# A change to a kernel

A Trainium2 kernel in raw Bass. Each change is traced through the code before it is run; then its result is given, and at the end why.

## The inputs

From the reference program:

~~~python
kernel_name = 'mk_gnn_resnorm_d2_gnn_r8_6a9ec3'
~~~

The reference program's inputs, by name, type and shape:

~~~text
x: float32 [6250, 128]
src: int32 [100000]
dst: int32 [100000]
edge_attr_2: float32 [100000, 2]
edge_attr_8: float32 [100000, 8]
L0_gnn_Wq: float32 [128, 128]
L0_gnn_bq: float32 [128]
L0_gnn_Wk: float32 [128, 128]
L0_gnn_bk: float32 [128]
L0_gnn_Wv: float32 [128, 128]
L0_gnn_bv: float32 [128]
L0_gnn_Wo: float32 [128, 128]
L0_gnn_bo: float32 [128]
L1_gnn_eW1: float32 [258, 128]
L1_gnn_eb1: float32 [128]
L1_gnn_eW2: float32 [128, 128]
L1_gnn_eb2: float32 [128]
L1_gnn_nW1: float32 [256, 128]
L1_gnn_nb1: float32 [128]
L1_gnn_nW2: float32 [128, 128]
L1_gnn_nb2: float32 [128]
~~~

## The kernel

This version passes the check below. Parts that the changes do not touch are left out, as marked.

~~~python
from contextlib import ExitStack
import concourse.bass as bass
from concourse import mybir
ALU = mybir.AluOpType
ACT = mybir.ActivationFunctionType
AX_X = mybir.AxisListType.X
F32 = mybir.dt.float32
BF16 = mybir.dt.bfloat16
I32 = mybir.dt.int32
P = 128
N = 6250
E = 100000
F = 128
H = 8
D = F // H
NW = -(-N // P)
NP = NW * P
# ... lines 18 to 20 left out
G = 4
NT = -(-(E // P + NW) // (2 * G)) * 2 * G
# ... lines 23 to 25 left out
C_ATTR, C_DST, C_SL, C_ID = 8, 10, 11, 12
# ... lines 27 to 42 left out
def semaphores(nc, stack, names):
    return [stack.enter_context(nc.semaphore(n)) for n in names.split()]
# ... lines 45 to 48 left out
    def enter_context(self, context):
        got = super().enter_context(context)
        self.taken.append(got)
        return got
def wait_count(eng, sem, count):
    if not isinstance(count, int) or count > 0:
        eng.wait_ge(sem, count)
def constants(c):
    nc, k = c.nc, c.stack
    sb = lambda n, s, d: k.enter_context(nc.sbuf_tensor(n, s, d))
    c.iota = sb("iota", [P, P], F32)
    c.iotab = sb("iota_by_tile", [P, P, PG], BF16)
    c.ident = sb("ident", [P, P], F32)
    c.identb = sb("identb", [P, P], BF16)
    c.tri = sb("tri", [P, P], BF16)
    c.ones = sb("ones", [P, P], BF16)
# ... lines 65 to 70 left out
    (s_set, s_lane) = semaphores(nc, c.sems, "const_set lane_number")
# ... lines 72 to 99 left out
            def _(act):
                act.wait_ge(s_lane, 2)
                act.activation(c.mark[:, :], lf[:, :], ACT.Exp, scale=-MARK)
                act.activation(c.unmark[:, :], lf[:, :], ACT.Exp, scale=MARK)
# ... lines 104 to 117 left out
        def _(pool):
            pool.memset(e.ids["src"][tail, LASTE:ET], NW * P).then_inc(s_def, 1)
            pool.memset(e.ids["dst"][tail, LASTE:ET], 0).then_inc(s_def, 1)
            pool.memset(e.attr[tail, LASTE * 2:ET * 2], 0.0).then_inc(e.s_tail, 1)
            pool.memset(e.mask[tail, LASTE * H:ET * H], 0.0).then_inc(e.s_tail, 1)
            pool.wait_ge(s_def, 2)
            pool.wait_ge(e.s_tail, 2)
            pool.memset(c.rfill[:, :, :], 0.0).then_inc(s_zero, 1)
            pool.wait_ge(s_zero, 1)
            pool.memset(c.rfill[:, :, C_SL:C_ID + 1], -1.0).then_inc(s_zero, 1)
            pool.memset(c.fill[:, :], 0.0).then_inc(e.s_tail, 1)
            pool.memset(e.rec[:, :, C_ID + 1:R], 0.0).then_inc(s_rcopy, 1)
        @block.sync
        def _(sp):
            sp.wait_ge(s_def, 2)
            for s in SIDES:
                for to, given in edge_parts(e.ids[s], a[s], 1):
                    sp.dma_start(to, given).then_inc(s_ids, 16)
            sp.wait_ge(e.s_tail, 2)
            for buf, name, n in ((e.attr, "edge_attr_2", 2), (e.mask, "edge_attr_8", H)):
                for to, given in edge_parts(buf, a[name].rearrange("e c -> (e c)"), n):
                    sp.dma_start(to, given).then_inc(e.s_in, 16)
            sp.wait_ge(s_zero, 2)
        @block.vector
        def _(dve):
            dve.wait_ge(s_ids, 64)
            dve.tensor_scalar(e.tmpi[:, :], e.ids["src"][:, :], 7, None, ALU.arith_shift_right).then_inc(s_win, 1)
            dve.wait_ge(s_win, 1)
            dve.tensor_copy(e.hi[:, :], e.tmpi[:, :]).then_inc(s_win, 1)
            dve.wait_ge(s_win, 2)
            dve.tensor_scalar(e.tmpi[:, :], e.ids["src"][:, :], P - 1, None, ALU.bitwise_and).then_inc(s_lane, 1)
            dve.wait_ge(s_lane, 1)
            dve.tensor_copy(e.lane[:, :], e.tmpi[:, :]).then_inc(s_lane, 1)
            dve.tensor_copy(e.rec[:, :, C_SL], e.tmpi[:, :]).then_inc(s_lane, 1)
        @block.scalar
        def _(act):
            act.wait_ge(s_ids, 64)
            act.activation(e.rec[:, :, C_ID], e.ids["src"][:, :], ACT.Copy).then_inc(s_rcopy, 1)
            act.activation(e.rec[:, :, C_DST], e.ids["dst"][:, :], ACT.Copy).then_inc(s_rcopy, 1)
# ... lines 157 to 165 left out
def each_pair(eng, step, lead=0, lag=0):
# ... lines 167 to 179 left out
def count_nodes(c, e):
    nc = c.nc
    s_win, s_lane, s_mm, s_step, s_turn, s_past, s_row, s_cnt, s_pre = semaphores(
        nc, c.sems, "count_windows count_lanes counted base_step ends_turned tile_past tile_windows "
        "node_counts nodes_before")
    s_z, s_f, s_io, s_rec = semaphores(nc, c.sems, "zero_set float_masks tile_iota record_attrs")
    with ExitStack() as t:
        sb = lambda n, s, d: t.enter_context(nc.sbuf_tensor(n, s, d))
# ... lines 188 to 209 left out
            def _(sp):
                for j in range(NT // RF):
                    sp.dma_start(c.rec_dram[:, j * RF * R:(j + 1) * RF * R],
                                 c.rfill[:, :, :].rearrange("p t r -> p (t r)")).then_inc(c.s_rfill, 16)
            @block.gpsimd
            def _(pool):
                pool.memset(zero[:, :], 0.0).then_inc(s_z, 1)
                pool.memset(endc[:, :], 1e9).then_inc(s_z, 1)
                pool.iota(tii[:, :], pattern=[[1, CT], [CT, CHUNKS]], base=0, channel_multiplier=0).then_inc(s_io, 1)
                pool.wait_ge(s_io, 1)
                pool.tensor_copy(tio[:, :], tii[:, :]).then_inc(s_io, 1)
                pool.memset(e.start[:, NW:WC], NOSLOT).then_inc(s_z, 1)
            @block.scalar
            def _(act):
                act.activation(onef[:, :], c.ones[:, :], ACT.Copy).then_inc(s_f, 1)
                act.activation(trif[:, :], c.tri[:, :], ACT.Copy).then_inc(s_f, 1)
                act.wait_ge(e.s_in, 64)
                act.activation(e.rec[:, :, 0:H], e.mask[:, :].rearrange("p (t h) -> p t h", h=H), ACT.Copy).then_inc(s_rec, 1)
                act.activation(e.rec[:, :, C_ATTR:C_ATTR + 2], e.attr[:, :].rearrange("p (t h) -> p t h", h=2),
                               ACT.Copy).then_inc(s_rec, 1)
# ... lines 230 to 292 left out
    (s_turn,) = semaphores(nc, c.sems, "scatter_turn")
    (s_x, s_kout, s_w, s_bias, s_parts, s_mm, s_qv, s_k) = semaphores(
        nc, c.sems, "x_in k_out w_in qkv_bias place_parts qkv_ready qv_read k_read")
    with ExitStack() as t:
        sb = lambda n, s, d: t.enter_context(nc.sbuf_tensor(n, s, d))
# ... lines 298 to 541 left out
RING = 4
def each_group(eng, step, lead=0, lag=0, groups=NG, rings=1):
# ... lines 544 to 550 left out
def group_at(g, r, by, groups=NG):
# ... lines 552 to 561 left out
def load_records(c):
# ... lines 563 to 565 left out
    with ExitStack() as t:
        rows = t.enter_context(nc.sbuf_tensor("lane_rows", [P, LB, P], BF16))
        ps = [t.enter_context(nc.psum_tensor(f"ps_lanes{b}", [P, 1024], BF16)) for b in range(2)]
        with nc.Block() as block:
            @block.sync
            def _(sp):
                for j in range(LB):
                    t0, n = j * P, min(P, NT - j * P)
                    sp.dma_start(c.rec[:, t0:t0 + n, :].rearrange("p t r -> p (t r)"),
                                 c.rec_dram[:, t0 * R:(t0 + n) * R]).then_inc(s_r[j], 16)
                for j in range(LB):
                    t0, n = j * P, min(P, NT - j * P)
                    sp.wait_ge(s_row, j + 1)
                    sp.dma_start(c.lanes_dram[t0:t0 + n, :], rows[0:n, j, :]).then_inc(s_out, 16)
                sp.wait_ge(s_out, 16 * LB)
            @block.vector
            def _(dve):
                for j in range(LB):
                    t0, n = j * P, min(P, NT - j * P)
                    dve.wait_ge(s_r[j], 16)
                    dve.tensor_copy(c.lane[:, t0:t0 + n], c.rec[:, t0:t0 + n, C_SL]).then_inc(s_l, 1)
            @block.tensor
            def _(pe):
                for j in range(LB):
                    t0, n = j * P, min(P, NT - j * P)
                    pe.wait_ge(s_l, j + 1)
                    wait_count(pe, s_row, j - 1)
                    pe.transpose(ps[j % 2][0:n, 0:P], c.lane[:, t0:t0 + n], c.identb[:, :]).then_inc(s_t, 1)
            @block.scalar
            def _(act):
                for j in range(LB):
                    n = min(P, NT - j * P)
                    act.wait_ge(s_t, j + 1)
                    act.activation(rows[0:n, j, :], ps[j % 2][0:n, 0:P], ACT.Copy).then_inc(s_row, 1)
def lanes_of(c, t0, n):
    flat = c.lanes_dram.rearrange("t n -> (t n)")
    return row_vector(flat[bass.ds(t0 * P, n * P)], n * P)
def score(c):
# ... lines 604 to 610 left out
    s_turn, s_init = semaphores(nc, c.sems, "sc_gather_turn sc_init")
# ... lines 612 to 614 left out
    with ExitStack() as t:
        sb = lambda n, s, d: t.enter_context(nc.sbuf_tensor(n, s, d))
# ... lines 617 to 627 left out
        with nc.Block() as block:
            @block.sync
            def _(sp):
                def lanes(g, r):
                    wait_count(sp, s_oht, g - 1)
                    sp.dma_start(lane_rows[:, r % 2, :], lanes_of(c, g * SG, SG)).then_inc(s_lr[r % 2], 16)
                each_group(sp, lanes, rings=2, groups=NS)
# ... lines 635 to 656 left out
            def _(dve):
# ... lines 658 to 669 left out
                flat = dot[:, :, :].rearrange("p k h -> p (k h)")
# ... lines 671 to 700 left out
            def _(act):
                def lines(g, r):
                    if r % 2 == 0:
                        return
                    act.wait_ge(s_line, g + 1)
                    act.activation(c.sc[:, bass.ds((g - 1) * GH, P)], psl[:, 0:P], ACT.Copy).then_inc(s_kept, 2)
                    act.wait_ge(s_idt, g + 1)
                    wait_count(act, s_steps, g - 1)
                    if not (isinstance(g, int) and g == 1):
                        act.activation(c.idt[:, 0:1], c.idt[:, P:P + 1], ACT.Copy).then_inc(s_shift, 2)
                        act.wait_ge(s_shift, g - 1)
                    act.activation(c.idt[:, 1:P + 1], psi[:, 0:P], ACT.Copy).then_inc(s_idk, 2)
                each_group(act, lines, rings=2, groups=NS)
# ... lines 714 to 747 left out
        sb = lambda n, s, d: t.enter_context(nc.sbuf_tensor(n, s, d))
# ... lines 749 to 844 left out
            def _(act):
                for q in range(QUARTERS):
                    qs = slice(q * QL, (q + 1) * QL)
                    act.wait_ge(s_less, q + 1)
                    act.activation(s[:, qs], s[:, qs], ACT.Exp).then_inc(s_exp, 1)
# ... lines 850 to 864 left out
def weigh(c):
# ... lines 866 to 871 left out
    s_turn, s_added, s_pad = semaphores(nc, c.sems, "we_scatter_turn we_sum_free we_padded")
# ... lines 873 to 877 left out
    with ExitStack() as t:
        sb = lambda n, s, d: t.enter_context(nc.sbuf_tensor(n, s, d))
# ... lines 880 to 896 left out
        with nc.Block() as block:
            @block.gpsimd
            def _(pool):
                def scatter(g, r):
                    pool.wait_ge(s_out, g + 1)
                    pool.wait_ge(s_idx, g + 1)
                    pool.sem_inc(s_turn, 1)
                    for k in range(G):
                        wait_count(pool, s_sent[k], 16 * g)
                        pool.sem_inc(s_added, 1)
                        pool.indirect_dma_start(c.acc_dram[k][:, :], bass.IndirectOffsetOnAxis(ap=idx[:, r, k:k + 1], axis=0),
                                                rows[:, r, k, 0:F], None, compute_op=ALU.add).then_inc(s_sent[k], 16)
                each_group(pool, scatter)
                for k in range(G):
                    pool.wait_ge(s_sent[k], 16 * NG)
            @block.vector
            def _(dve):
# ... lines 914 to 924 left out
                def front(g, r):
                    wait_count(dve, s_tr, g - 1)
                    rec = c.rec[:, bass.ds(g * G, G), :]
                    lane_onehot(dve, c, g * G, G, oh[:, r % 2]).then_inc(s_oh, 1)
                    wait_count(dve, s_same, g - RING + 1)
                    dve.tensor_copy(dst[:, r, :], rec[:, :, C_DST]).then_inc(s_dst, 1)
                    wait_count(dve, s_pick, g - RING + 1)
                    dve.tensor_scalar(away[:, r, :], rec[:, :, C_DST], c.trash[:, 0:1], None,
                                      ALU.subtract).then_inc(s_away, 1)
                def alike(g, r):
# ... lines 935 to 937 left out
                    dve.tensor_tensor(same[:, b], psd[:, :].rearrange("p (k e) -> p k e", k=G),
                                      dst[:, r, :].unsqueeze(2).to_broadcast([P, G, P]), ALU.is_equal).then_inc(s_same, 1)
                def weighed(g, r):
# ... lines 941 to 945 left out
                    dve.tensor_tensor(con[:, b, :, 0:F].rearrange("p k (h d) -> p k h d", d=D),
                                      psv[b][:, :].rearrange("p (k h d) -> p k h d", h=H, d=D),
                                      ex.unsqueeze(3).to_broadcast([P, G, H, D]), ALU.mult).then_inc(s_con, 1)
                def test(g, r):
                    b = r % 2
                    dve.wait_ge(s_out, g + 1)
                    dve.scalar_tensor_tensor(out=first[:, b, :], in0=rows[:, r, :, F], scalar=c.unmark[:, 0:1],
                                             in1=c.two[:, :], op0=ALU.mult, op1=ALU.is_lt).then_inc(s_first, 1)
                def choose(g, r):
                    b = r % 2
                    dve.wait_ge(s_first, g + 1)
                    dve.tensor_tensor(pick[:, b, :], first[:, b, :], away[:, r, :], ALU.mult).then_inc(s_pick, 1)
# ... lines 958 to 973 left out
            def _(act):
                def weights(g):
# ... lines 976 to 998 left out
            def _(pe):
                pe.wait_ge(s_pad, 1)
# ... lines 1001 to 1045 left out
BW = 4
BATCHES = NW // BW + 1
CH = 7
def each_batch(eng, step, lead=0, lag=0):
# ... lines 1050 to 1062 left out
    for by, work in works:
# ... lines 1064 to 1067 left out
def row_vector(v, n):
    return v.rearrange("(o n) -> o n", o=1).to_broadcast([P, n])
def bias_rows(pe, ps, one, bias, m):
    pe.matmul(ps[:, 0:m * F].rearrange("p (w f) -> p w f", f=F), one[:, :],
              bias[:, :].unsqueeze(1).to_broadcast([1, m, F]), start=True, stop=False)
def normalise_table(c, name, rows, last):
    nc = c.nc
    (s_eps, s_sum, s_mean, s_cen, s_sq, s_var, s_std, s_rstd, s_norm, s_out) = semaphores(
        nc, c.sems, " ".join(f"{name}_{n}" for n in "eps sum mean centred square var std rstd normed out".split()))
    with ExitStack() as t:
        sb = lambda n, s, d: t.enter_context(nc.sbuf_tensor(name + n, s, d))
# ... lines 1079 to 1086 left out
        with nc.Block() as block:
            @block.gpsimd
            def _(pool):
                pool.memset(eps[:, :], EPS).then_inc(s_eps, 1)
            @block.vector
            def _(dve):
                def subtotal(j, ws):
                    dve.tensor_reduce(total[:, ws], table[:, ws, :], AX_X, ALU.add).then_inc(s_sum, 1)
                def means(j, ws):
                    dve.wait_ge(s_sum, j + 1)
                    dve.tensor_scalar(mean[:, ws], total[:, ws], 1.0 / F, None, ALU.mult).then_inc(s_mean, 1)
                def centre(j, ws):
                    dve.wait_ge(s_mean, j + 1)
                    dve.tensor_tensor(table[:, ws, :], table[:, ws, :],
                                      mean[:, ws].unsqueeze(2).to_broadcast([P, CH, F]), ALU.subtract).then_inc(s_cen, 1)
                def variance(j, ws):
                    dve.wait_ge(s_sq, j + 1)
                    dve.tensor_reduce(var[:, ws], sq[:, j % 2], AX_X, ALU.add).then_inc(s_var, 1)
# ... lines 1105 to 1107 left out
                def scale(j, ws):
                    dve.wait_ge(s_rstd, j + 1)
                    dve.tensor_tensor(table[:, ws, :], table[:, ws, :],
                                      rstd[:, ws].unsqueeze(2).to_broadcast([P, CH, F]), ALU.mult).then_inc(s_norm, 1)
                for j in range(NW // CH + 2):
                    for by, work in ((0, subtotal), (-2, inverse), (0, means), (-2, scale), (0, centre), (-1, variance)):
                        if 0 <= j + by < NW // CH:
                            work(j + by, slice((j + by) * CH, (j + by + 1) * CH))
            @block.scalar
            def _(act):
# ... lines 1118 to 1122 left out
                def deviations(j):
                    ws = slice(j * CH, (j + 1) * CH)
                    act.wait_ge(s_var, j + 1)
                    act.activation(std[:, ws], var[:, ws], ACT.Sqrt, bias=eps[:, 0:1], scale=1.0 / F).then_inc(s_std, 1)
# ... lines 1127 to 1132 left out
            def _(sp):
# ... lines 1134 to 1140 left out
                if last < P:
                    sp.dma_start(rows[(NW - 1) * P:(NW - 1) * P + last, :],
                                 c.work[0:last, (NW - 1) * F:NW * F]).then_inc(s_out, 16)
                    stores += 1
                sp.wait_ge(s_out, 16 * stores)
def middle(c, a):
# ... lines 1147 to 1149 left out
    (s_w, s_set, s_sum, s_tr, s_acc, s_o, s_res, s_tot, s_mean, s_cen, s_sq, s_var, s_std, s_rstd, s_norm, s_xtr, s_x1t,
     s_ab, s_b, s_part, s_rest) = semaphores(nc, c.sems, names)
    s_in = semaphores(nc, c.sems, "mi_in0 mi_in1")
# ... lines 1153 to 1158 stand in the diff
        part = sb("mi_parts", [P, 2, 2, BW * F], F32)
        tot = sb("mi_totals", [P, 2, BW * F], F32)
        accs = sb("mi_accs", [P, 2, BW * P], F32)
# ... lines 1162 to 1168 left out
        rstd = sb("mi_rstds", [P, 2, BW], F32)
        rest = sb("mi_rests", [P, 2, BW * F], F32)
        bt = sb("mi_bts", [P, 2, BW, F], F32)
# ... lines 1172 to 1180 stand in the diff
        psa = [t.enter_context(nc.psum_tensor(f"ps_mi_a{b}", [P, 512], F32)) for b in range(2)]
        psb = [t.enter_context(nc.psum_tensor(f"ps_mi_b{b}", [P, 512], F32)) for b in range(2)]
        size = batch_size
        nodes = lambda g: slice(g * BW * P, g * BW * P + size(g) * P)
        def works(step, *order):
            for by, work in order:
                if 0 <= step + by < BATCHES:
                    work(step + by, (step + by) % 2, size(step + by))
# ... lines 1189 to 1197 stand in the diff
                    pool.wait_ge(s_b, g + 1)
                    pool.dma_start(batch_rows(c.b_dram, g), bt[:, b, 0:m, :]).then_inc(s_bo[b], 16)
                for g in range(BATCHES):
                    store(g, g % 2, size(g))
                for b in range(2):
                    pool.wait_ge(s_bo[b], 16 * len(range(b, BATCHES, 2)))
                    pool.wait_ge(s_xo[b], 16 * len(range(b, BATCHES, 2)))
            @block.sync
            def _(sp):
                def load(g, b, m):
                    wait_count(sp, s_sum, 3 * (g - 1))
# ... lines 1209 to 1227 stand in the diff
                flat = lambda v: v.rearrange("p w f -> p (w f)")
                def sums(g, b, m):
                    n = m * F
                    rows = lambda k: flat(cin[:, b, k])[:, 0:n]
# ... lines 1232 to 1237 left out
                def residual(g, b, m):
# ... lines 1239 to 1243 left out
                    dve.tensor_tensor(flat(y[:, b])[:, 0:n], pso[b][:, 0:n], flat(xr[:, b])[:, 0:n], ALU.add).then_inc(s_res, 1)
                    dve.wait_ge(s_res, g + 1)
                    dve.tensor_reduce(total[:, b, 0:m], y[:, b, 0:m, :], AX_X, ALU.add).then_inc(s_tot, 1)
                    dve.wait_ge(s_tot, g + 1)
                    dve.tensor_scalar(mean[:, b, 0:m], total[:, b, 0:m], 1.0 / F, None, ALU.mult).then_inc(s_mean, 1)
                    dve.wait_ge(s_mean, g + 1)
                    dve.tensor_tensor(y[:, b, 0:m, :], y[:, b, 0:m, :], mean[:, b, 0:m].unsqueeze(2).to_broadcast([P, m, F]),
                                      ALU.subtract).then_inc(s_cen, 1)
                def variance(g, b, m):
                    dve.wait_ge(s_sq, g + 1)
                    dve.tensor_reduce(var[:, b, 0:m], sq[:, 0:m, :], AX_X, ALU.add).then_inc(s_var, 1)
                def scale(g, b, m):
# ... lines 1256 to 1258 left out
                    dve.tensor_tensor(y[:, b, 0:m, :], y[:, b, 0:m, :], rstd[:, b, 0:m].unsqueeze(2).to_broadcast([P, m, F]),
                                      ALU.mult).then_inc(s_norm, 1)
                def first_rest(g, b, m):
                    n = m * F
                    dve.wait_ge(s_part, 3 * g + 1)
                    dve.tensor_tensor(rest[:, 0, 0:n], psa[b][:, 0:n], c.tab[:, 0, nodes(g)], ALU.subtract).then_inc(s_rest, 1)
                def second_rest(g, b, m):
                    n = m * F
# ... lines 1267 to 1278 stand in the diff
                    act.activation(sq[:, 0:m, :], y[:, b, 0:m, :], ACT.Square).then_inc(s_sq, 1)
                def deviations(g, b, m):
                    act.wait_ge(s_var, g + 1)
                    act.activation(std[:, b, 0:m], var[:, b, 0:m], ACT.Sqrt, bias=eps[:, 0:1], scale=1.0 / F).then_inc(s_std, 1)
                def first_part(g, b, m):
                    act.wait_ge(s_ab, g + 1)
                    act.activation(c.tab[:, 0, nodes(g)], psa[b][:, 0:m * F], ACT.Copy).then_inc(s_part, 1)
# ... lines 1286 to 1289 left out
                def later_part(j):
                    def work(g, b, m):
                        act.wait_ge(s_rest, 2 * g + j)
                        act.activation(c.tab[:, j, nodes(g)], rest[:, j - 1, 0:m * F], ACT.Copy).then_inc(s_part, 1)
                    return work
# ... lines 1295 to 1300 left out
                    act.activation(c.x1t[:, nodes(g)], psx[:, 0:m * P], ACT.Copy).then_inc(s_x1t, 1)
                for step in range(-2, BATCHES + 1):
                    works(step, (0, squares), (-1, first_part), (0, deviations), (-1, destination_half), (2, sums_in),
# ... lines 1304 to 1310 stand in the diff
                    for k in range(m):
                        ins = pe.transpose(pst[:, k * P:(k + 1) * P], tot[:, b, k * F:(k + 1) * F], c.ident[:, :])
# ... lines 1313 to 1322 stand in the diff
                    ins.then_inc(s_o, 1)
                def turn_rows(g, b, m):
                    pe.wait_ge(s_norm, g + 1)
                    wait_count(pe, s_x1t, g)
                    for k in range(m):
                        ins = pe.transpose(psx[:, k * P:(k + 1) * P], y[:, b, k, :], c.ident[:, :])
                    ins.then_inc(s_xtr, 1)
                def halves(g, b, m):
# ... lines 1331 to 1398 stand in the diff
             "ed_o ed_f ed_sums ed_added ed_bias")
    (s_w, s_pad, s_ohf, s_tr, s_att, s_oht, s_idx, s_at, s_z, s_h, s_o, s_f, s_sum,
# ... lines 1401 to 1414 stand in the diff
        b2k = sb("b_2_rows", [P, F], BF16)
        lane_rows = sb("ed_lane_rows", [P, 2, 2 * GP], BF16)
        ohf = sb("ed_ohf", [P, RING, G, P], F32)
# ... lines 1418 to 1421 left out
        attr = sb("ed_attrs", [P, RING, P], BF16)
# ... lines 1423 to 1426 left out
        pso = [t.enter_context(nc.psum_tensor(f"ps_ed_o{b}", [P, 512], F32)) for b in range(2)]
        pss = [t.enter_context(nc.psum_tensor(f"ps_ed_s{b}", [P, 512], F32)) for b in range(2)]
        with nc.Block() as block:
            @block.sync
            def _(sp):
                sp.dma_start(w2[:, :], a["eW2"]).then_inc(s_w, 16)
                sp.dma_start(b2[:, :], row_vector(a["eb2"], F)).then_inc(s_w, 16)
                def lanes(g, r):
                    if r % 2 == 0:
                        wait_count(sp, s_oht, g - 2)
                        sp.dma_start(lane_rows[:, r // 2, :], lanes_of(c, g * G, 2 * G)).then_inc(s_lr[r // 2], 16)
# ... lines 1438 to 1444 stand in the diff
                    pool.sem_inc(s_turn, 1)
                    for k in range(G):
                        pool.indirect_dma_start(bg[:, r, k * F:(k + 1) * F], None, c.b_dram[:, :],
                                                bass.IndirectOffsetOnAxis(ap=idx[:, r, k:k + 1], axis=0)
                                                ).then_inc(s_b[r], 16)
                each_group(pool, gather)
            @block.vector
            def _(dve):
                def index(g, r):
                    wait_count(dve, s_b[r], (g - r) * (16 * G // RING))
                    dve.tensor_copy(idx[:, r, :], c.rec[:, bass.ds(g * G, G), C_DST]).then_inc(s_idx, 1)
                def front(g, r):
                    dve.wait_ge(s_lr[r // 2], ring_count(g, r, 16))
                    wait_count(dve, s_z, g - RING + 1)
# ... lines 1459 to 1462 left out
                    dve.tensor_copy(attr[:, r, 0:K].rearrange("p (j x) -> p j x", j=3),
                                    parts[:, bass.ds(g * 6 * G, 6 * G)].unsqueeze(1).to_broadcast([P, 3, 6 * G])
                                    ).then_inc(s_at, 1)
                def by_edges(g, r):
                    wait_count(dve, s_sum, g - RING + 1)
                    dve.tensor_tensor(ohf[:, r], c.iota[:, :].unsqueeze(1).to_broadcast([P, G, P]),
                                      c.lane[:, bass.ds(g * G, G)].unsqueeze(2).to_broadcast([P, G, P]),
# ... lines 1470 to 1477 left out
                def step(g, r):
                    for by, work in ((3, index), (2, front), (0, by_edges), (-3, back)):
                        at, slot, there = group_at(g, r, by)
                        if there:
                            work(at, slot)
                dve.memset(c.vals[:, :], 0.0).then_inc(s_add, 1)
                dve.wait_ge(s_pad, 1)
                dve.wait_ge(s_w, 32)
                n = 0
                for j in range(3):
                    dve.tensor_copy(b2p[:, j, :], b2[:, :]).then_inc(s_bias, 1)
                    n += 1
                    dve.wait_ge(s_bias, n)
                    if j < 2:
                        dve.tensor_tensor(b2[:, :], b2[:, :], b2p[:, j, :], ALU.subtract).then_inc(s_bias, 1)
                        n += 1
                        dve.wait_ge(s_bias, n)
                dve.tensor_scalar(b2k[:, :], b2p[:, 0, :], c.ident[:, 0:1], None, ALU.mult).then_inc(s_bias, 1)
                for j in (1, 2):
                    n += 1
                    dve.wait_ge(s_bias, n)
                    dve.scalar_tensor_tensor(out=b2k[:, :], in0=b2p[:, j, :], scalar=c.ident[:, j:j + 1],
                                             in1=b2k[:, :], op0=ALU.mult, op1=ALU.add).then_inc(s_bias, 1)
                each_group(dve, step, lead=3, lag=3, rings=2)
            @block.scalar
            def _(act):
                def turned(g, r):
                    act.wait_ge(s_tr, g + 1)
                    wait_count(act, s_z, g - 1)
                    act.activation(att[:, r % 2, :], pst[:, 0:P], ACT.Copy).then_inc(s_att, 1)
                def hidden(g, r):
                    act.wait_ge(s_z, g + 1)
# ... lines 1510 to 1523 left out
            def _(pe):
                pe.wait_ge(s_w, 32)
                pe.wait_ge(s_bias, 8)
                def turn(g, r):
                    pe.wait_ge(s_at, g + 1)
                    wait_count(pe, s_att, g)
                    pe.transpose(pst[:, 0:P], attr[:, r, :], c.identb[:, :]).then_inc(s_tr, 1)
                def inputs(g, r):
# ... lines 1532 to 1545 left out
                    ins.then_inc(s_z, 1)
# ... lines 1547 to 1556 left out
                def sums(g, r):
# ... lines 1558 to 1571 left out
def node_mlp(c, a):
    nc = c.nc
    s_w, s_set, s_pre, s_hid, s_o, s_res = semaphores(nc, c.sems, "nm_in nm_set nm_pre nm_hid nm_o nm_res")
    s_x = semaphores(nc, c.sems, "nm_x1_in0 nm_x1_in1")
    with ExitStack() as t:
        sb = lambda n, s, d: t.enter_context(nc.sbuf_tensor(n, s, d))
# ... lines 1578 to 1580 left out
        b1 = sb("b_n1", [P, 1], F32)
        b2 = sb("b_n2", [1, F], F32)
        one = sb("nm_one", [1, P], F32)
# ... lines 1584 to 1586 left out
        pso = [t.enter_context(nc.psum_tensor(f"ps_nm_o{b}", [P, 512], F32)) for b in range(2)]
        with nc.Block() as block:
            @block.gpsimd
            def _(pool):
                pool.memset(one[:, :], 1.0).then_inc(s_set, 1)
            @block.sync
            def _(sp):
                sp.dma_start(wx[:, :], a["nW1"][0:F, :]).then_inc(s_w, 16)
                sp.dma_start(wa[:, :], a["nW1"][F:2 * F, :]).then_inc(s_w, 16)
                sp.dma_start(w2[:, :], a["nW2"]).then_inc(s_w, 16)
                sp.dma_start(b1[:, :], a["nb1"].rearrange("(n o) -> n o", o=1)).then_inc(s_w, 16)
                sp.dma_start(b2[:, :], a["nb2"].rearrange("(o n) -> o n", o=1)).then_inc(s_w, 16)
                def load(g, b):
                    wait_count(sp, s_res, g - 1)
                    sp.dma_start(xr[:, b, 0:batch_size(g), :], batch_rows(c.x1_dram, g)).then_inc(s_x[b], 16)
                each_batch(sp, load)
            @block.tensor
            def _(pe):
                pe.wait_ge(s_w, 80)
                pe.wait_ge(s_set, 1)
# ... lines 1607 to 1621 left out
            def _(act):
                act.wait_ge(s_w, 80)
                def hidden(g, b):
                    n = batch_size(g) * P
                    act.wait_ge(s_pre, g + 1)
                    wait_count(act, s_o, g - 1)
                    act.activation(hid[:, b, 0:n], psh[b][:, 0:n], ACT.Silu, bias=b1[:, 0:1]).then_inc(s_hid, 1)
                each_batch(act, hidden)
            @block.vector
            def _(dve):
                def add(g, b):
                    m = batch_size(g)
                    dve.wait_ge(s_x[b], batch_count(g, b))
                    dve.wait_ge(s_o, g + 1)
                    dve.tensor_tensor(c.work[:, bass.ds(g * BW * F, m * F)], pso[b][:, 0:m * F],
                                      xr[:, b, 0:m, :].rearrange("p w f -> p (w f)"), ALU.add).then_inc(s_res, 1)
                each_batch(dve, add)
def clear_semaphores(c, sems):
    nc = c.nc
    with nc.Block() as block:
        @block.gpsimd
        def _(pool):
            for s in sems:
                pool.sem_clear(s)
def program(nc, a, out):
    with ExitStack() as stack:
        c = Ctx()
        c.nc, c.stack = nc, stack
        dram = lambda n, s: nc.dram_tensor(n, s, F32, kind="Internal").ap()
        c.k_dram = dram("k_rows_dram", [NP, F])
        c.b_dram = dram("b_rows_dram", [NP, F])
        c.x1_dram = dram("x1_rows_dram", [NP, F])
        c.rec_dram = dram("records_dram", [P, NT * R])
        c.lanes_dram = nc.dram_tensor("lanes_dram", [NT, P], BF16, kind="Internal").ap()
# ... lines 1656 to 1659 left out
        sb = lambda st, n, s, d: st.enter_context(nc.sbuf_tensor(n, s, d))
        with Epoch() as c.sems:
            constants(c)
            c.tab = sb(stack, "tab", [P, 3, NP], BF16)
            c.qtab = c.tab[:, :, :].rearrange("p j n -> p (j n)")[:, 0:2 * NP].bitcast(F32)
            c.lane = sb(stack, "lanes", [P, NT], BF16)
            c.rec = sb(stack, "records", [P, NT, R], F32)
            with ExitStack() as values:
                c.vtab = sb(values, "value_tab", [P, NP], F32)
                with ExitStack() as st:
# ... lines 1670 to 1674 left out
                    e.rec = c.rec[:, 0:ET, :]
                    c.rfill = sb(st, "rfill", [P, RF, R], F32)
                    c.fill = sb(st, "zero_rows", [P, ZC * F], F32)
                    with ExitStack() as st2:
                        e.tmpi = sb(st2, "tmp_int", [P, ET], I32)
                        e.attr = sb(st2, "attr_in", [P, ET * 2], F32)
# ... lines 1681 to 1684 left out
                with ExitStack() as st:
                    c.sc = sb(st, "scores", [P, LINE], F32)
                    with ExitStack() as st2:
# ... lines 1688 to 1691 left out
                        score(c)
                        softmax(c)
                    weigh(c)
# ... lines 1695 to 1702 stand in the diff
            normalise_table(c, "norm2", out, LAST)
def kernel(**inputs):
    import numpy as np
# ... lines 1706 to 1721 left out
~~~

## The check

Each version is built for the chip and then run in the instruction-level simulator with its race detector on. The run must end, and the outputs must be finite and agree with the reference within bounds. A version can fail by a data race, a semaphore race, a deadlock, NaN or inf, wrong values, a read of memory that it has not written, or a refusal by the build. The simulator fills memory that was never written with NaN and refuses most reads of bytes that still belong to an earlier tile.

## Change 1, to the kernel above

~~~diff
--- before.py
+++ after.py
@@ -1153,6 +1153,10 @@
     s_x = semaphores(nc, c.sems, "mi_x_in0 mi_x_in1")
     s_bo = semaphores(nc, c.sems, "mi_b_out0 mi_b_out1")
     s_xo = semaphores(nc, c.sems, "mi_x1_out0 mi_x1_out1")
+    s_ap, s_ar, s_wr, s_wz, s_wp, s_sel, s_bias = semaphores(
+        nc, c.sems, "mi_attr_part mi_attr_rest mi_attr_w mi_attr_w_zeroed mi_attr_w_part mi_attr_select mi_bias")
+    K = 9 * 2 * G
+    AT = NT // BATCHES
     with ExitStack() as t:
         sb = lambda n, s, d: t.enter_context(nc.sbuf_tensor(n, s, d))
         cin = sb("mi_rows", [P, 2, ACC, BW, F], F32)
@@ -1172,9 +1176,14 @@
         eps = sb("mi_eps", [P, 1], F32)
         wo = sb("w_o", [P, F], F32)
         w1 = sb("w_1", [P, 2 * F], F32)
-        bo = sb("b_o", [1, F], F32)
-        b1 = sb("b_1", [1, F], F32)
-        one = sb("mi_one", [1, P], F32)
+        bo = sb("b_o", [P, F], F32)
+        bop = sb("b_o_parts", [P, 3, F], BF16)
+        bok = sb("b_o_rows", [P, F], BF16)
+        arest = sb("mi_attr_rests", [P, AT, 2], F32)
+        wr = sb("mi_attr_wr", [P, F], F32)
+        wp = sb("mi_attr_wps", [P, 3, F], BF16)
+        pair = sb("mi_attr_pair", [P, K // 2], F32)
+        sel = sb("mi_attr_sels", [P, 3, G], F32)
         pst = t.enter_context(nc.psum_tensor("ps_mi_t", [P, 512], F32))
         psx = t.enter_context(nc.psum_tensor("ps_mi_x", [P, 512], F32))
         pso = [t.enter_context(nc.psum_tensor(f"ps_mi_o{b}", [P, 512], F32)) for b in range(2)]
@@ -1189,9 +1198,14 @@
         with nc.Block() as block:
             @block.gpsimd
             def _(pool):
-                pool.memset(one[:, :], 1.0).then_inc(s_set, 1)
+                pool.memset(wr[:, :], 0.0).then_inc(s_wz, 1)
                 pool.memset(eps[:, :], EPS).then_inc(s_set, 1)
                 pool.memset(xr[:, :, :, :], 0.0).then_inc(s_set, 1)
+                pool.wait_ge(s_wz, 1)
+                for n in range(K // 2):
+                    pool.dma_start(wr[2 * n:2 * n + 2, :], a["eW1"][2 * F:2 * F + 2, :]).then_inc(s_wr, 16)
+                for n in range(3):
+                    pool.dma_start(wr[K + n:K + n + 1, :], a["eb1"].rearrange("(o n) -> o n", o=1)).then_inc(s_wr, 16)
                 def store(g, b, m):
                     pool.wait_ge(s_norm, g + 1)
                     pool.dma_start(batch_rows(c.x1_dram, g), y[:, b, 0:m, :]).then_inc(s_xo[b], 16)
@@ -1209,19 +1223,18 @@
                     for n in range(ACC):
                         sp.dma_start(cin[:, b, n, 0:m, :], batch_rows(c.acc_dram[n], g)).then_inc(s_in[b], 16)
                     if g == 0:
-                        sp.wait_ge(s_set, 3)
+                        sp.wait_ge(s_set, 2)
                     wait_count(sp, s_res, g - 1)
                     if m == BW:
                         sp.dma_start(xr[:, b, :, :], batch_rows(a["x"], g)).then_inc(s_x[b], 16)
                     else:
                         sp.dma_start(xr[0:LAST, b, 0, :], a["x"][N - LAST:N, :]).then_inc(s_x[b], 16)
+                sp.dma_start(bo[:, :], row_vector(a["bo"], F)).then_inc(s_w, 16)
                 for step in range(BATCHES):
                     if step == 1:
                         sp.dma_start(wo[:, :], a["WoT"]).then_inc(s_w, 16)
-                        sp.dma_start(bo[:, :], a["bo"].rearrange("(o n) -> o n", o=1)).then_inc(s_w, 16)
                         sp.dma_start(w1[:, 0:F], a["eW1"][0:F, :]).then_inc(s_w, 16)
                         sp.dma_start(w1[:, F:2 * F], a["eW1"][F:2 * F, :]).then_inc(s_w, 16)
-                        sp.dma_start(b1[:, :], a["eb1"].rearrange("(o n) -> o n", o=1)).then_inc(s_w, 16)
                     works(step, (0, load))
             @block.vector
             def _(dve):
@@ -1267,12 +1280,77 @@
                     dve.wait_ge(s_part, 3 * g + 2)
                     wait_count(dve, s_part, 3 * g)
                     dve.tensor_tensor(rest[:, 1, 0:n], rest[:, 0, 0:n], c.tab[:, 1, nodes(g)], ALU.subtract).then_inc(s_rest, 1)
-                dve.wait_ge(s_set, 3)
+                def bias_of_sums():
+                    dve.wait_ge(s_w, 16)
+                    n = 0
+                    for j in range(3):
+                        dve.tensor_copy(bop[:, j, :], bo[:, :]).then_inc(s_bias, 1)
+                        n += 1
+                        dve.wait_ge(s_bias, n)
+                        if j < 2:
+                            dve.tensor_tensor(bo[:, :], bo[:, :], bop[:, j, :], ALU.subtract).then_inc(s_bias, 1)
+                            n += 1
+                            dve.wait_ge(s_bias, n)
+                    dve.tensor_scalar(bok[:, :], bop[:, 0, :], c.ident[:, 0:1], None, ALU.mult).then_inc(s_bias, 1)
+                    for j in (1, 2):
+                        n += 1
+                        dve.wait_ge(s_bias, n)
+                        dve.scalar_tensor_tensor(out=bok[:, :], in0=bop[:, j, :], scalar=c.ident[:, j:j + 1],
+                                                 in1=bok[:, :], op0=ALU.mult, op1=ALU.add).then_inc(s_bias, 1)
+                flats = arest[:, :, :].rearrange("p (g k) j -> p g (k j)", k=G)
+                def attribute(i):
+                    def work(g, b, m):
+                        view = c.attr_parts[:, g * 6 * AT:(g + 1) * 6 * AT].rearrange(
+                            "p (g i x) -> p g i x", i=3, x=2 * G)[:, :, i, :]
+                        if i == 0:
+                            wait_count(dve, s_ap, 3 * g)
+                            dve.tensor_copy(arest[:, :, :], c.rec[:, g * AT:(g + 1) * AT, C_ATTR:C_ATTR + 2]).then_inc(s_ar, 1)
+                            dve.wait_ge(s_ar, 3 * g + 1)
+                        else:
+                            dve.wait_ge(s_ap, 3 * g + i)
+                            done = c.attr_parts[:, g * 6 * AT:(g + 1) * 6 * AT].rearrange(
+                                "p (g i x) -> p g i x", i=3, x=2 * G)[:, :, i - 1, :]
+                            dve.tensor_tensor(flats, flats, done, ALU.subtract).then_inc(s_ar, 1)
+                            dve.wait_ge(s_ar, 3 * g + i + 1)
+                        dve.tensor_copy(view, flats).then_inc(s_ap, 1)
+                    return work
+                def attribute_weights():
+                    dve.wait_ge(s_wr, 16 * (K // 2 + 3))
+                    for i in range(3):
+                        dve.tensor_copy(wp[:, i, :], wr[:, :]).then_inc(s_wp, 1)
+                        dve.wait_ge(s_wp, 2 * i + 1)
+                        dve.tensor_tensor(wr[:, :], wr[:, :], wp[:, i, :], ALU.subtract).then_inc(s_wp, 1)
+                        dve.wait_ge(s_wp, 2 * i + 2)
+                    dve.tensor_reduce(pair[:, :], c.ident[:, 0:K].rearrange("p (n a) -> p n a", a=2), AX_X,
+                                      ALU.add).then_inc(s_sel, 1)
+                    dve.wait_ge(s_sel, 1)
+                    dve.tensor_reduce(sel[:, :, :], pair[:, :].rearrange("p (j i k) -> p j k i", j=3, i=3), AX_X,
+                                      ALU.add).then_inc(s_sel, 1)
+                    dve.wait_ge(s_sel, 2)
+                    dve.tensor_tensor(sel[:, :, :], sel[:, :, :], c.ident[:, K:K + 3].unsqueeze(2).to_broadcast([P, 3, G]),
+                                      ALU.add).then_inc(s_sel, 1)
+                    dve.wait_ge(s_sel, 3)
+                    n = 3
+                    for k in range(G):
+                        dve.tensor_scalar(c.attr_weights[:, k, :], wp[:, 0, :], sel[:, 0, k:k + 1], None,
+                                          ALU.mult).then_inc(s_sel, 1)
+                        n += 1
+                        for i in (1, 2):
+                            dve.wait_ge(s_sel, n)
+                            dve.scalar_tensor_tensor(out=c.attr_weights[:, k, :], in0=wp[:, i, :], scalar=sel[:, i, k:k + 1],
+                                                     in1=c.attr_weights[:, k, :], op0=ALU.mult, op1=ALU.add).then_inc(s_sel, 1)
+                            n += 1
+                dve.wait_ge(s_set, 2)
                 for step in range(-2, BATCHES + 1):
-                    works(step, (0, residual), (2, sums), (0, variance), (-1, first_rest), (0, scale), (-1, second_rest))
+                    if step == -2:
+                        bias_of_sums()
+                    if step == BATCHES - 4:
+                        attribute_weights()
+                    works(step, (0, residual), (2, sums), (0, attribute(0)), (0, variance), (-1, first_rest), (0, attribute(1)),
+                          (0, scale), (-1, second_rest), (0, attribute(2)))
             @block.scalar
             def _(act):
-                act.wait_ge(s_set, 3)
+                act.wait_ge(s_set, 2)
                 def squares(g, b, m):
                     act.wait_ge(s_cen, g + 1)
                     wait_count(act, s_var, g)
@@ -1304,7 +1382,6 @@
                           (-1, later_part(1)), (0, rows_turned), (-1, later_part(2)))
             @block.tensor
             def _(pe):
-                pe.wait_ge(s_set, 1)
                 def turn(g, b, m):
                     pe.wait_ge(s_sum, 3 * g + 3)
                     wait_count(pe, s_acc, g)
@@ -1313,10 +1390,12 @@
                     ins.then_inc(s_tr, 1)
                 def project(g, b, m):
                     if g == 0:
-                        pe.wait_ge(s_w, 80)
+                        pe.wait_ge(s_w, 64)
+                        pe.wait_ge(s_bias, 8)
                     pe.wait_ge(s_acc, g + 1)
                     wait_count(pe, s_res, g - 1)
-                    bias_rows(pe, pso[b], one, bo, m)
+                    pe.matmul(pso[b][:, 0:m * F].rearrange("p (w f) -> p w f", f=F), c.ones[:, :],
+                              bok[:, :].unsqueeze(1).to_broadcast([P, m, F]), start=True, stop=False)
                     for k in range(m):
                         ins = pe.matmul(pso[b][:, k * F:(k + 1) * F], accs[:, b, k * P:(k + 1) * P], wo[:, :],
                                         start=False, stop=(k == m - 1))
@@ -1331,68 +1410,13 @@
                     pe.wait_ge(s_x1t, g + 1)
                     wait_count(pe, s_rest, 2 * (g - 2) + 1)
                     wait_count(pe, s_b, g - 1)
-                    bias_rows(pe, psa[b], one, b1, m)
                     for k in range(m):
                         x = c.x1t[:, (g * BW + k) * P:(g * BW + k + 1) * P]
-                        pe.matmul(psa[b][:, k * F:(k + 1) * F], x, w1[:, 0:F], start=False, stop=(k == m - 1))
+                        pe.matmul(psa[b][:, k * F:(k + 1) * F], x, w1[:, 0:F], start=True, stop=True)
                         ins = pe.matmul(psb[b][:, k * F:(k + 1) * F], x, w1[:, F:2 * F], start=True, stop=True)
                     ins.then_inc(s_ab, 1)
                 for step in range(-2, BATCHES + 1):
                     works(step, (1, project), (-1, halves), (2, turn), (0, turn_rows))
-def attribute_parts(c, a, parts, weights):
-    nc = c.nc
-    s_w, s_part, s_rest, s_wp, s_sel, s_z = semaphores(nc, c.sems, "ap_w ap_part ap_rest ap_wp ap_sel ap_zeroed")
-    K = 9 * 2 * G
-    with ExitStack() as t:
-        sb = lambda n, s, d: t.enter_context(nc.sbuf_tensor(n, s, d))
-        rest = sb("ap_rests", [P, NT, 2], F32)
-        wr = sb("ap_wr", [P, F], F32)
-        wp = sb("ap_wps", [P, 3, F], BF16)
-        pair = sb("ap_pair", [P, K // 2], F32)
-        sel = sb("ap_sels", [P, 3, G], F32)
-        with nc.Block() as block:
-            @block.gpsimd
-            def _(pool):
-                pool.memset(wr[:, :], 0.0).then_inc(s_z, 1)
-            @block.sync
-            def _(sp):
-                sp.wait_ge(s_z, 1)
-                for n in range(K // 2):
-                    sp.dma_start(wr[2 * n:2 * n + 2, :], a["eW1"][2 * F:2 * F + 2, :]).then_inc(s_w, 16)
-            @block.vector
-            def _(dve):
-                view = lambda i: parts.rearrange("p (g i x) -> p g i x", i=3, x=2 * G)[:, :, i, :]
-                flat = rest[:, :, :].rearrange("p (g k) j -> p g (k j)", k=G)
-                attrs = c.rec[:, :, C_ATTR:C_ATTR + 2]
-                dve.tensor_copy(rest[:, :, :], attrs).then_inc(s_rest, 1)
-                dve.wait_ge(s_rest, 1)
-                for i in range(3):
-                    dve.tensor_copy(view(i), flat).then_inc(s_part, 1)
-                    dve.wait_ge(s_part, i + 1)
-                    if i < 2:
-                        dve.tensor_tensor(flat, flat, view(i), ALU.subtract).then_inc(s_rest, 1)
-                        dve.wait_ge(s_rest, i + 2)
-                dve.wait_ge(s_w, 16 * (K // 2))
-                for i in range(3):
-                    dve.tensor_copy(wp[:, i, :], wr[:, :]).then_inc(s_wp, 1)
-                    dve.wait_ge(s_wp, 2 * i + 1)
-                    dve.tensor_tensor(wr[:, :], wr[:, :], wp[:, i, :], ALU.subtract).then_inc(s_wp, 1)
-                    dve.wait_ge(s_wp, 2 * i + 2)
-                dve.tensor_reduce(pair[:, :], c.ident[:, 0:K].rearrange("p (n a) -> p n a", a=2), AX_X,
-                                  ALU.add).then_inc(s_sel, 1)
-                dve.wait_ge(s_sel, 1)
-                dve.tensor_reduce(sel[:, :, :], pair[:, :].rearrange("p (j i k) -> p j k i", j=3, i=3), AX_X,
-                                  ALU.add).then_inc(s_sel, 1)
-                dve.wait_ge(s_sel, 2)
-                n = 2
-                for k in range(G):
-                    dve.tensor_scalar(weights[:, k, :], wp[:, 0, :], sel[:, 0, k:k + 1], None, ALU.mult).then_inc(s_sel, 1)
-                    n += 1
-                    for i in (1, 2):
-                        dve.wait_ge(s_sel, n)
-                        dve.scalar_tensor_tensor(out=weights[:, k, :], in0=wp[:, i, :], scalar=sel[:, i, k:k + 1],
-                                                 in1=weights[:, k, :], op0=ALU.mult, op1=ALU.add).then_inc(s_sel, 1)
-                        n += 1
 def edges(c, a):
     nc = c.nc
     names = ("ed_weights ed_padded ed_onehot_f ed_turned ed_attr_t ed_onehot_t ed_index ed_attr ed_z ed_h "
@@ -1401,14 +1425,12 @@
      s_add, s_bias) = semaphores(nc, c.sems, names)
     s_lr = semaphores(nc, c.sems, "ed_lanes_in0 ed_lanes_in1")
     s_b = semaphores(nc, c.stack, "ed_b_in0 ed_b_in1 ed_b_in2 ed_b_in3")
-    (s_turn,) = semaphores(nc, c.sems, "ed_gather_turn")
+    s_turn, s_ones = semaphores(nc, c.sems, "ed_gather_turn ed_ones_set")
     K = 9 * 2 * G
     GP = G * P
     with ExitStack() as t:
         sb = lambda n, s, d: t.enter_context(nc.sbuf_tensor(n, s, d))
-        parts = c.work[:, 0:NT * 3].bitcast(BF16)
-        wc = sb("w_attr", [P, G, F], BF16)
-        attribute_parts(c, a, parts, wc)
+        parts, wc = c.attr_parts, c.attr_weights
         w2 = sb("w_2", [P, F], F32)
         b2 = sb("b_2", [P, F], F32)
         b2p = sb("b_2_parts", [P, 3, F], BF16)
@@ -1438,7 +1460,9 @@
                 each_group(sp, lanes, rings=2)
             @block.gpsimd
             def _(pool):
-                pool.memset(attr[:, :, :], 0.0).then_inc(s_pad, 1)
+                pool.memset(attr[:, :, :], 0.0).then_inc(s_ones, 1)
+                pool.wait_ge(s_ones, 1)
+                pool.memset(attr[:, :, K:K + 3], 1.0).then_inc(s_pad, 1)
                 def gather(g, r):
                     pool.wait_ge(s_idx, g + 1)
                     wait_count(pool, s_z, g - RING + 1)
@@ -1695,8 +1719,10 @@
             clear_semaphores(c, c.sems.taken)
         with ExitStack() as c.sems:
             c.x1t = sb(stack, "x1t", [P, NP], F32)
+            c.work = sb(stack, "work", [P, NP], F32)
+            c.attr_parts = c.work[:, 0:NT * 3].bitcast(BF16)
+            c.attr_weights = sb(stack, "attr_weights", [P, G, F], BF16)
             middle(c, a)
-            c.work = sb(stack, "work", [P, NP], F32)
             c.vals = sb(stack, "vals", [P, NP], F32)
             edges(c, a)
             node_mlp(c, a)
~~~

### Trace

1. The hunks in order.
- `middle` gains `s_ap, s_ar, s_wr, s_wz, s_wp, s_sel, s_bias`, `K = 72` and `AT = NT // BATCHES`.
- SBUF: `one` and `b1` go; `bo` becomes [P, F]; `bop, bok, arest, wr, wp, pair, sel` are added.
- Pool: memset of `wr`, then 36 + 3 loads on `s_wr`; `s_set` now totals 2.
- SP: the `bo` load moves ahead of the step loop; the `b1` load goes; `s_w` totals 64.
- DVE: `bias_of_sums`, `attribute(i)`, `attribute_weights`.
- ACT: waits for `s_set` 2. PE: its `s_set` wait goes; the bias comes from `c.ones` and `bok`; `halves` has no bias matmul.
- `attribute_parts` is removed. `edges` reads `c.attr_parts` and `c.attr_weights`, and columns K to K+2 of `attr` become 1.0. `c.work` is allocated before `middle`.

2. Shapes. NW = 49 and E//P = 781, so 830/8 rounds up to 104 and NT = 832. BATCHES = 49//4 + 1 = 13, and AT = 64 with 13·64 = 832 exactly. `c.work[:, 0:2496]` as BF16 has 4992 elements = 6·832. Batch g takes 384 elements, viewed as 16 groups × 3 × 8; `flats` is 16 × 8. Batch 12 ends at 4992. All tiles are covered.

3. `s_set` after `one` is gone. Pool increments it for `eps` and `xr` only, total 2. SP, DVE and ACT wait for 2. PE's wait guarded `one`, which no longer exists; `c.ones` was filled in an earlier block. No count is left at 3.

4. `wr`: are the row loads ordered after the memset? Pool waits `s_wz` 1 before issuing, and the memset raised it. Rows 0..71 and 72..74 are disjoint. DVE waits `16 * (K // 2 + 3)` = 16·39 = 624, the full total of that semaphore, so every load has landed.

5. `attribute(i)`. For g = 0: copy to `arest` makes `s_ar` 1, view 0 makes `s_ap` 1; then i = 1 waits `s_ap` 1, subtracts, waits `s_ar` 2, and makes `s_ap` 2; i = 2 ends at `s_ar` 3, `s_ap` 3. For g = 1, i = 0 waits `s_ap` 3 before overwriting `arest`, then `s_ar` 4. At g = 12 the waits are 36 and 37. Each read after write and write after read on `arest` has a wait.

6. `attribute_weights`. `pair` is [P, 36] = 3·3·4 and reduces over i to `sel` [P, 3, 4]. Adding `ident[:, K:K+3]` puts row 72+j on part j for every k. The `s_sel` waits are 1, 2, 3, then n = 4, 5 inside k = 0, and so on, each after the preceding write to that k. Rows 72..74 hold `eb1`, so with three columns of ones the three parts sum to the bias. The block runs at step 9, inside -2..13. The matmul that uses these rows is in left-out lines; `attr` is transposed over its full width.

7. `edges` padding. The 0.0 memset raises `s_ones`, Pool waits 1, and the 1.0 memset raises `s_pad`. DVE's printed `wait_ge(s_pad, 1)` now follows both, and its copies touch 0:K only. That area is closed.

8. `halves`: up to four matmuls with `start=True, stop=True` at disjoint 128-column ranges of one bank. The Trainium skill's PSUM page says a first matmul clears bits, not data, and nothing accumulates afterwards here. Values survive, and the bias arrives in the edge matmul instead.

9. `bias_of_sums` arithmetic. Increments on `s_bias`: three copies, two subtractions, one scaling, two fused adds, making 8. PE waits 8. `bok` has part p on partition p for p = 0..2 and zero elsewhere, so `ones.T @ bok` gives the bias row. The DVE waits run 1 to 5, then 6 and 7, each after the write it needs.

10. What does `dve.wait_ge(s_w, 16)` prove? SP issues `sp.dma_start(bo[:, :], row_vector(a["bo"], F)).then_inc(s_w, 16)`, then in step 0 the batch 0 loads with `sp.wait_ge(s_set, 2)` (from Pool), and at step 1 `wo`, `w1[:, 0:F]` and `w1[:, F:2 * F]`, all with `.then_inc(s_w, 16)`. In step 0 `wait_count(sp, s_sum, -3)` and `wait_count(sp, s_res, -1)` do nothing.

11. Does anything hold the `wo` load until `bo` has landed or DVE has passed its wait? Between them SP waits only for Pool's two memsets; the step 1 load comes after the weight loads. DVE signals nothing that SP waits for. So up to four transfers, 64 units, can be in flight on `s_w` while DVE waits for 16. For example, 10 units from `bo` and 6 from `wo` meet the wait with part of `bo` absent.

12. Does queue order close it? The Trainium skill's DMA page says that a transfer's engines each post their own increment, that completion is not FIFO per issuing engine, and that two DMAs in flight sharing one semaphore let a lower threshold pass early. It does not close. PE's `wait_ge(s_w, 64)` is the full total and is sound, but DVE reads `bo` in `tensor_copy(bop[:, 0, :], bo[:, :])` straight after the early wait.

13. Surrounding usage resolves the comparison. The passing `middle` waited only for 80, the sum of five loads. `load_records` has one semaphore per load, `s_r[j]`, for partial waits. `s_lr`, `s_x` and `s_in` alternate by slot, and their next use is held by a consumer's count. The new wait for 16 out of 64 has neither protection.

14. Space: `work` adds 25088 B during `middle`, the small buffers and `attr_weights` about 4.5 KB. R, ACC and PG are in left-out lines, so no total can be formed. No cycle appears: Pool's loads need only its own memset, and the `bo` load needs nothing.

15. Weighing: counts, views and arithmetic hold. The one fault found is the partial wait on `s_w`, present because the increments of `bo` and of the weights are unordered against it. A stale read of `bo` would follow only on some timings, whereas the ambiguous wait exists on every schedule and is met at the start of the block. The forecast is that a semaphore race is reported.

Verdict before the run: it fails with a semaphore race (chance of passing: 10 in 100).

### Result

The version failed with a semaphore race.

~~~text
SemaphoreRace: SP (I-7150) increments semaphore 221:mi_in from 16 to 32 and is not ordered after DVE (I-7239)'s wait for it >= 16, which can be met by SP (I-7143) (incremented it to 16) and also by this update: on hardware the wait may pass after either.
~~~

## Trying a fix

Steps 10 to 12 found this fault: DVE (I-7239) waits for 16 on mi_in, which is s_w; I-7143 is the `bo` load, and SP's I-7150, the `wo` load, raises 16 to 32 unordered. A hold on `s_bias` 1 before `wo` orders all weight increments after that wait.

~~~diff
--- before.py
+++ after.py
@@ -1233,4 +1233,5 @@
                 for step in range(BATCHES):
                     if step == 1:
+                        sp.wait_ge(s_bias, 1)
                         sp.dma_start(wo[:, :], a["WoT"]).then_inc(s_w, 16)
                         sp.dma_start(w1[:, 0:F], a["eW1"][0:F, :]).then_inc(s_w, 16)
~~~

DVE's first copy raises `s_bias` after its wait for `s_w` 16, so all three weight increments follow that wait. PE keeps the full totals, 64 and 8. No cycle arises: DVE needs only `s_set` 2 and the `bo` load, both available before SP's step 1. No semaphore or SBUF byte is added. What remains is a value or ordering fault in left-out lines, such as the edge matmul over rows K to K+2; that weighs little. Chance of passing: 87 in 100.

The patched version passed the check.

The run confirms that the wait on `s_bias` 1 removes the reported race without a cycle; it was not run on a chip. The patch cures the fault but orders more than needed: `wo`, both `w1` loads and the batch loads that SP issues behind them are held until DVE's first copy has finished. The change's early `bo` load stays, but its overlap with those loads is lost; a semaphore for `bo` alone would keep it.

## Why change 1 failed

The deciding rule is stated by the message and by the Trainium skill's DMA page: transfers in flight on one semaphore can meet a lower threshold before the first has landed. Before the change, `pe.wait_ge(s_w, 80)`, the full total of five loads, protected these lines. A chip could be harmed: DVE could copy stale bytes of `bo` into `bop`. That outcome was not run.

The trace in hindsight. The trace's forecast was right, and steps 10 and 12 hold. Step 13 holds too: "The passing `middle` waited only for 80" speaks of `s_w`, whose only printed wait there was PE's for the full total.

Step 11 is too wide in "DVE signals nothing that SP waits for": SP waits for DVE's `s_sum` and `s_res` in later loads, and the sentence holds up to the issue of the weight loads, which is all the argument needs.

Step 9 stands: 3 + 2 + 1 + 2 = 8 increments, and the DVE waits are 1 to 7. Step 14's 4.5 KB is not net growth: it counts `bo`, which already took 512 B per partition, and leaves out the 1024 B that `one` and `b1` gave back, so these buffers add 3008 B.

Steps 6 and 14 rested partly on left-out lines, the edge matmul and the space total; the patched version's pass settles both for the simulator. The trace named no second fault, and the run showed none.

To carry over. When a load is given an earlier consumer that waits for only part of a shared DMA semaphore's total, check whether anything orders the other loads' increments after that wait, or after the increments that the wait counts.
